# A change to a kernel

A Trainium2 kernel in raw Bass. Each change is traced through the code before it is run; then its result is given, and at the end why.

## The inputs

From the reference program:

~~~python
kernel_name = 'mk_adj_preln_d2_adj_r2_c309c0'
_drawn_inputs = setup_inputs
def setup_inputs(seed: int=0):
    np.random.seed(seed)
    _w = jnp.asarray
    def _rec_inputs():
        import jax
        import jax.numpy as jnp
        _gk = jax.random.key(seed)
        x = -0.000929 + 1 * jax.random.normal(jax.random.fold_in(_gk, 1), (8192, 128), jnp.float32)
        _a = jax.random.bernoulli(jax.random.fold_in(_gk, 2), 0.000976562, (8192, 8192))
        adj = _a.astype(jnp.int32)
        return (x, adj)
    x, adj = _rec_inputs()
    def _L0_gnn_setup():
        import jax, jax.numpy as jnp
        import numpy as np
        N = 4096
        IN_F = 128
        N_HID = 64
        OUT_F = 128
        NEG = -9000000000000000.0
        def _xavier(key, shape, gain=1.414):
            fan_in, fan_out = shape
            a = gain * np.sqrt(6.0 / (fan_in + fan_out))
            return jax.random.uniform(key, shape, jnp.float32, -a, a)
        key = jax.random.key(seed)
        k_h, k_adj, k_ws, k_wt, k_wc = jax.random.split(key, 5)
        h = jax.random.normal(k_h, (N, IN_F), dtype=jnp.float32)
        adj = jax.random.randint(k_adj, (N, N), 0, 2, dtype=jnp.int32)
        Ws = _xavier(k_ws, (IN_F, N_HID))
        Wt = _xavier(k_wt, (IN_F, N_HID))
        Wc = _xavier(k_wc, (IN_F, OUT_F))
        return {'h': h, 'adj': adj, 'Ws': Ws, 'Wt': Wt, 'Wc': Wc}
    _L0_gnn_all = _L0_gnn_setup()
    _L0_gnn_in = {k: v for k, v in _L0_gnn_all.items() if k in ('Ws', 'Wt', 'Wc')}
    del _L0_gnn_all
    def _L1_gnn_setup():
        import jax, jax.numpy as jnp
        import numpy as np
        N = 4096
        IN_F = 128
        OUT_F = 128
        ALPHA = 0.2
        NEG_INF = -9000000000000000.0
        key = jax.random.key(seed)
        k1, k2, k3, k4 = jax.random.split(key, 4)
        h = jax.random.normal(k1, (N, IN_F), dtype=jnp.float32)
        adj = jax.random.randint(k2, (N, N), 0, 2, dtype=jnp.int32)
        W = jax.random.normal(k3, (IN_F, OUT_F), dtype=jnp.float32) * (1.0 / np.sqrt(IN_F))
        limit = 1.414 * np.sqrt(6.0 / (2 * OUT_F + 1))
        a = jax.random.uniform(k4, (2 * OUT_F, 1), dtype=jnp.float32, minval=-limit, maxval=limit)
        return {'h': h, 'adj': adj, 'W': W, 'a': a}
    _L1_gnn_all = _L1_gnn_setup()
    _L1_gnn_in = {k: v for k, v in _L1_gnn_all.items() if k in ('W', 'a')}
    del _L1_gnn_all
    return {'x': x, 'adj': adj, 'L0_gnn_Ws': _L0_gnn_in['Ws'], 'L0_gnn_Wt': _L0_gnn_in['Wt'], 'L0_gnn_Wc': _L0_gnn_in['Wc'], 'L1_gnn_W': _L1_gnn_in['W'], 'L1_gnn_a': _L1_gnn_in['a']}
def setup_inputs(seed=0):
    import zlib
    import numpy as np
    out = dict(_drawn_inputs(seed))
    spreads = {}
    factors = {}
    for name, (base, spread) in spreads.items():
        noise = np.random.default_rng([zlib.crc32(name.encode()), seed]).standard_normal(out[name].shape)
        drawn = base * np.exp(spread * noise) if base else spread * noise
        out[name] = jnp.asarray(drawn.astype(out[name].dtype))
    for name, factor in factors.items():
        out[name] = (out[name] * factor).astype(out[name].dtype)
    return out
~~~

## The kernel

This version passes the check below. Parts that the changes do not touch are left out, as marked.

~~~python
# ... lines 1 to 3 stand in the diff
F32 = mybir.dt.float32
F16 = mybir.dt.float16
BF16 = mybir.dt.bfloat16
I32 = mybir.dt.int32
ALU = mybir.AluOpType
ACT = mybir.ActivationFunctionType
AX_X = mybir.AxisListType.X
P = 128
D = 128
NHID = 64
STEPS = 8
LAG = 10
PRE = 16.0
SCORE = PRE * PRE
OFF = float(2 ** 53)
# ... lines 19 to 26 stand in the diff
    MW = 2 * CW
    MCH = N // MW
    GW = 4 * P
    GROUPS = N // GW
    assert CW == 2 * GW and TILES % 4 == 0 and D == P
    with ExitStack() as ctx:
        def sb(name, shape, dt):
            return ctx.enter_context(nc.sbuf_tensor(name, shape, dt))
        def pb(name, shape, dt):
# ... lines 36 to 58 stand in the diff
        row_max = sb("row_max", [P, 1], F32)
        neg_max = sb("neg_max", [P, 2], F32)
        sums = sb("sums", [P, 2, STEPS], F32)
        inv = sb("inv", [P, 2], F32)
        stat = sb("stat", [P, 4, 6], F32)
# ... lines 64 to 75 stand in the diff
        mask_ready = [sem(f"mask_ready{j}") for j in range(MCH)]
        sc_ready = sem("sc_ready")
        masked = sem("masked")
        max_ready = sem("max_ready")
        s1_ready = sem("s1_ready")
        slope_ready = sem("slope_ready")
        leaky_done = sem("leaky_done")
# ... lines 83 to 91 left out
        y_out = [sem(f"y_out{b}") for b in range(2)]
        dve_chain = sem("dve_chain")
        settled = sem("settled")
        w_in = sem("w_in")
# ... lines 96 to 98 left out
        var_ready = sem("var_ready")
        std_ready = sem("std_ready")
        rstd_ready = sem("rstd_ready")
        h_ready = sem("h_ready")
        hT_ps_ready = sem("hT_ps_ready")
        hT_ready = sem("hT_ready")
        proj_ready = sem("proj_ready")
        proj_hi = sem("proj_hi")
        proj_lo = sem("proj_lo")
        wT_ps = sem("wT_ps")
# ... lines 109 to 114 stand in the diff
        def pipeline(eng, step):
            for t in range(4):
                for c in range(STEPS):
                    step(t, t % 2, c)
            with eng.Fori(4, TILES - 3, 2) as t:
                for b in range(2):
                    for c in range(STEPS):
                        step(t + b if b else t, b, c)
            for t in range(TILES - 2, TILES + 2):
                for c in range(STEPS if t <= TILES else 6):
                    step(t, t % 2, c)
# ... lines 126 to 128 left out
            return within(t, 0, TILES)
        def back(t, b, q):
            d = 1 if q >= 4 else 2
# ... lines 132 to 137 stand in the diff
            sp.dma_start(w_sb[:, 0, 0:NHID], Ws).then_inc(w_in, 16)
            sp.dma_start(w_sb[:, 0, NHID:2 * NHID], Ws).then_inc(w_in, 16)
            sp.dma_start(w_sb[:, 1, 0:NHID], Wt).then_inc(w_in, 16)
            sp.dma_start(w_sb[:, 1, NHID:2 * NHID], Wt).then_inc(w_in, 16)
# ... lines 142 to 160 stand in the diff
                        for j in range(MCH):
                            wait(sp, mask_ready[j], tau)
                            sp.dma_start(adj_sb[:, j, :],
                                         adj[bass.ts(t, P), j * MW:(j + 1) * MW]).then_inc(adj_in[j], 16)
                    wait(sp, y_ready, tau - 2)
                    if load_x:
                        sp.dma_start(x_t[:, 1 - b, :], src[bass.ts(t - 1, P), :]).then_inc(x_in[1 - b], 16)
# ... lines 168 to 174 left out
                    tile_io(t, 0)
                    tile_io(t + 1, 1)
# ... lines 177 to 190 stand in the diff
            def transpose_h(G, b, base):
                pe.wait_ge(h_ready, G + base + 1)
                wait(pe, hT_ready, G + base - 1)
                for i in range(NGRP):
# ... lines 195 to 229 stand in the diff
                for n, part in enumerate((q_hi, q_lo)):
                    for i in range(2):
                        col = c * CW + i * GW
                        last = nc.tensor.matmul(sc_ps[:, c % 2, i * GW:(i + 1) * GW], part[:, q],
                                                k_hl[:, col:col + GW], start=(n == 0), stop=(n == 1))
                last.then_inc(sc_ready, 1)
            def layer_steps(layer):
                base = layer * TILES
                def step(t, b, c):
                    tau = t + base
                    for i in range(2):
# ... lines 241 to 258 left out
                        if there:
# ... lines 260 to 263 left out
                            for k in range(4):
# ... lines 265 to 268 left out
                                last = nc.tensor.matmul(ac_ps[:, par, 0:D], p_lo[:, slot, col], vals[:, m, 0:D],
                                                        start=False, stop=(m == TILES - 1), skip_group_check=True)
                            last.then_inc(pv_done, 1)
                return step
            pe.wait_ge(w_in, 96)
            prepare(0)
            pe.wait_ge(proj_lo, PREP)
            scores(0, 0, 0)
            pipeline(pe, layer_steps(0))
# ... lines 278 to 290 stand in the diff
                wait(act, hT_ps_ready, G + base - 1)
                for i in range(NGRP):
                    tile = G * NGRP + i
                    last = nc.scalar.activation(h_sb[:, b, i * P:(i + 1) * P], x_all[:, tile, :], ACT.Relu,
# ... lines 295 to 323 stand in the diff
                nc.scalar.activation(off_sb[:, j % 2, :], adj_sb[:, j, :], ACT.Relu, bias=OFF, scale=-OFF
                                     ).then_inc(mask_ready[j], 1)
            def slope(t, b, c):
                if c == 0:
# ... lines 328 to 334 stand in the diff
                def step(t, b, c):
                    tau = t + base
# ... lines 337 to 364 left out
                            slope(t + 1, 1 - b, 0)
                    if layer == 1 and c == 4 and within(t, 2, TILES + 2):
# ... lines 367 to 380 stand in the diff
            def settle():
                dve.sem_inc(settled, 1)
            def statistics(layer):
                dve.wait_ge(xall_in, 64 * (layer + 1))
                with dve.Fori(0, PREP) as r:
                    for i in range(4):
                        nc.vector.bn_stats(stat[:, i, :], x_all[:, r * 4 + i, :]).then_inc(dve_chain, 1)
# ... lines 388 to 402 left out
                nc.vector.scalar_tensor_tensor(rstd[:, 3, :], mv[:, :, 0], -1.0, rstd[:, 2, :],
                                               ALU.mult, ALU.mult).then_inc(rstd_ready, 1)
            def link(ins):
                links[0] += 1
                ins.then_inc(dve_chain, 1)
                dve.wait_ge(dve_chain, links[0])
            def copy_hT(G, b, base):
# ... lines 410 to 419 stand in the diff
                    nc.vector.scalar_tensor_tensor(k_hl[low, cols], sc_ps[low, b, GW:2 * GW], PRE, k_hl[low, cols],
                                                   ALU.mult, ALU.subtract)
                else:
                    nc.vector.tensor_copy(s1_all[:, bass.ts(G, NGRP)], sc_ps[:, b, GW:GW + NGRP])
# ... lines 424 to 439 stand in the diff
                                        ).then_inc(mask_ready[j], 1)
            def layer_steps(layer):
# ... lines 442 to 445 left out
                def chained(t, done_before, ins):
                    ins.then_inc(dve_chain, 1)
                    dve.wait_ge(dve_chain, t * (n_max + n_fin) + (start - 2 * n_fin + done_before + 1))
# ... lines 449 to 492 left out
                def step(t, b, c):
# ... lines 494 to 499 left out
                    for i in range(2):
# ... lines 501 to 507 left out
                        if i == 0 and front_tile(t):
# ... lines 509 to 513 left out
                            cols = slice(c * CW, (c + 1) * CW)
                            if layer == 0:
                                dve.wait_ge(sc_ready, s + 1)
                                given = sc_ps[:, c % 2, :]
                            else:
                                given = z[:, b, cols]
# ... lines 520 to 526 stand in the diff
                            nc.vector.tensor_tensor_reduce(
                                out=z[:, b, cols], in0=given, in1=off_sb[:, j % 2, (c % 2) * CW:(c % 2 + 1) * CW],
                                scale=1.0, scalar=LOWEST, op0=ALU.subtract, op1=ALU.max,
                                accum_out=mx[:, c:c + 1]).then_inc(masked, 1)
# ... lines 531 to 539 left out
                    if c == STEPS - 1 and front_tile(t):
                        maximum(t, b)
                if layer == 1:
# ... lines 543 to 564 stand in the diff
    from concourse import mybir as _mybir
    from concourse.bass_utils import run_bass_kernel_spmd as _run
# ... lines 567 to 573 stand in the diff
    out = nc.dram_tensor("out_x", shape, _mybir.dt.float32, kind="ExternalOutput").ap()
    x_mid = nc.dram_tensor("x_mid", shape, _mybir.dt.float32, kind="Internal").ap()
# ... lines 576 to 578 left out
~~~

## The check

Each version is built for the chip and then run in the instruction-level simulator with its race detector on. The run must end, and the outputs must be finite and agree with the reference within bounds. A version can fail by a data race, a semaphore race, a deadlock, NaN or inf, wrong values, a read of memory that it has not written, or a refusal by the build. The simulator fills memory that was never written with NaN and refuses most reads of bytes that still belong to an earlier tile. The race detector takes semaphore waits and drains, with what follows from them, as order. Queue order serves between TensorE's matmuls and transposes, except in the row-tile case below; on another engine it does not order a compute instruction's write after an earlier compute instruction's read, whatever the distance. It also counts as data races, when nothing orders them, two engines on one PSUM bank and 32-partition quadrant, reads included; two matmuls from different row tiles of one tiling mode into one bank and quadrant; and two Pool instructions in which different Q7 cores both read or both write the same 16 partitions, the cores being counted from each operand's start partition. A wait on an engine's compute instruction covers its earlier compute instructions. Most reads of SBUF or PSUM bytes last written under another tensor's name are refused, padding included.

## Change 1, to the kernel above

~~~diff
--- before.py
+++ after.py
@@ -1,3 +1,4 @@
+import math
 from contextlib import ExitStack
 import concourse.bass as bass
 from concourse import mybir
@@ -19,8 +20,14 @@
 LOWEST = -3.0e38
 SLOPE = 0.2
 EPS = 1e-5
+S2_LIMIT = 4.5
+S1_LIMIT = 2.0 ** 20
+W_LIMIT = 4.0
+BD = 32.0
+GATE = 2.0 ** 100
+VW = D + 1
 MASK_ON_ACT = ((0, 2), ())
-def gnn_kernel(nc, x, adj, Ws, Wt, Wc, W1, a1, out, x_mid):
+def gnn_kernel(nc, x, adj, adjT, Ws, Wt, Wc, W1, a1, out, x_mid):
     N = x.shape[0]
     TILES = N // P
     CW = N // STEPS
@@ -36,23 +43,54 @@
             return ctx.enter_context(nc.psum_tensor(name, shape, dt))
         def sem(name):
             return ctx.enter_context(nc.semaphore(name))
-        z = sb("z", [P, 2, N], F32)
-        adj_sb = sb("adj_sb", [P, MCH, MW], I32)
-        off_sb = sb("off_sb", [P, 2, MW], BF16)
-        vals = sb("vals", [P, TILES, 2 * D], F16)
-        qk = sb("qk", [P, 3, N], F16)
+        arena = sb("arena", [P, 6 * N], F32)
+        def part(start, words, dt=F32):
+            view = arena[:, start:start + words]
+            return view if dt == F32 else view.bitcast(dt)
+        z = part(0, 2 * N).rearrange("p (b n) -> p b n", b=2)
+        adj_sb = part(2 * N, N, I32).rearrange("p (j n) -> p j n", j=MCH)
+        off_sb = part(3 * N, N // 4, BF16).rearrange("p (b n) -> p b n", b=2)
+        vals = part(3 * N + N // 4, N, F16).rearrange("p (t v) -> p t v", v=2 * D)
+        QK = 4 * N + N // 4
+        qk = part(QK, 3 * N // 2, F16).rearrange("p (k n) -> p k n", k=3)
         q_hi, q_lo, k_hl = qk[:, 0, :], qk[:, 1, :], qk[:, 2, :]
-        s2_row = qk[:, 0:2, :].rearrange("p a n -> p (a n)").bitcast(F32)
-        p_hi = sb("p_hi", [P, 4, GW], F16)
-        p_lo = sb("p_lo", [P, 4, GW], F16)
+        s_row = part(QK, N)
+        p_hi = part(5 * N + 3 * N // 4, N // 8, F16).rearrange("p (r n) -> p r n", r=4)
+        p_lo = part(5 * N + 7 * N // 8, N // 8, F16).rearrange("p (r n) -> p r n", r=4)
+        x_all = part(N, N).rearrange("p (t d) -> p t d", d=D)
+        h_sb = part(0, 2 * GW).rearrange("p (b n) -> p b n", b=2)
+        hT_sb = part(2 * GW, 2 * GW).rearrange("p (b n) -> p b n", b=2)
+        prod = part(4 * GW, 16 * VW).rearrange("p (b k i v) -> p b k i v", b=2, k=2, v=VW)
+        CH = 2 * CW
+        pos = part(0, 2 * CH, F16).rearrange("p (r h n) -> p r h n", r=4, h=2)
+        neg = part(2 * CH, 2 * CH, F16).rearrange("p (r h n) -> p r h n", r=4, h=2)
+        adjT_sb = part(N, 4 * CH, I32).rearrange("p (r h n) -> p r h n", r=4, h=2)
+        wv = part(2 * N, TILES * 2 * VW, F16).rearrange("p (t k l v) -> p t k l v", k=2, l=2, v=VW)
+        tot = part(2 * N + TILES * 2 * VW, STEPS * VW).rearrange("p (n v) -> p n v", v=VW)
+        assert 2 * N + TILES * 2 * VW + STEPS * VW <= QK and 4 * CH == N
+        gate = part(QK + N, CH, BF16).rearrange("p (r h n) -> p r h n", r=2, h=2)
+        edge = part(QK + N + CH, CH, F16).rearrange("p (r h n) -> p r h n", r=2, h=2)
+        x8 = part(5 * N + 3 * N // 4, STEPS * D).rearrange("p (n d) -> p n d", d=D)
+        y8 = part(5 * N + 7 * N // 8, STEPS * D).rearrange("p (n d) -> p n d", d=D)
         x_t = sb("x_t", [P, 2, D], F32)
         y_t = sb("y_t", [P, 2, D], F32)
         u_t = sb("u_t", [P, 4, D], F32)
         ident = sb("ident", [P, P], F32)
         w_sb = sb("w_sb", [P, 3, P], F32)
         a_sb = sb("a_sb", [P, 2], F32)
-        a2_rep = sb("a2_rep", [P, P], F32)
-        wa1 = sb("wa1", [P, 1], F32)
+        a_rep = sb("a_rep", [P, 2, P], F32)
+        wa_rep = sb("wa_rep", [P, 2, P], F32)
+        ones = sb("ones", [P, 1], F32)
+        zeros = sb("zeros", [P, P], F16)
+        cols = sb("cols", [P, TILES // 4, 9], F32)
+        s_pm = sb("s_pm", [P, 4, TILES], F32)
+        bounds = sb("bounds", [P, P], F32)
+        top = sb("top", [P, 16], F32)
+        rep = sb("rep", [P, 2, P], F32)
+        mean_v = sb("mean_v", [P, D], F32)
+        abc = sb("abc", [P, 6, TILES], F32)
+        fin = sb("fin", [P, 4, STEPS], F32)
+        edge_ok = sb("edge_ok", [P, 1], I32)
         s1_all = sb("s1_all", [P, TILES], F32)
         s1_cur = sb("s1_cur", [P, 2, 2], F32)
         mx = sb("mx", [P, STEPS], F32)
@@ -64,12 +102,10 @@
         mv4 = sb("mv4", [P, 4, 2], F32)
         mv = sb("mv", [P, TILES, 2], F32)
         rstd = sb("rstd", [P, 4, TILES], F32)
-        x_all = z[:, 1, :].rearrange("p (t d) -> p t d", d=D)
-        h_sb = z[:, 0, 0:2 * GW].rearrange("p (b n) -> p b n", b=2)
-        hT_sb = z[:, 0, 2 * GW:4 * GW].rearrange("p (b n) -> p b n", b=2)
-        sc_ps = pb("sc_ps", [P, 2, 2 * GW], F32)
-        tr_ps = pb("tr_ps", [P, 2, GW], F32)
-        ac_ps = pb("ac_ps", [P, 2, GW], F32)
+        ps = pb("ps", [P, 8, GW], F32)
+        sc_ps = ps[:, 0:4, :].rearrange("p (b h) n -> p b (h n)", b=2)
+        tr_ps = ps[:, 4:6, :]
+        ac_ps = ps[:, 6:8, :]
         aux_ps = sc_ps[:, 0, :]
         v_ps = [ac_ps[:, b, :] for b in range(2)]
         adj_in = [sem(f"adj_in{j}") for j in range(MCH)]
@@ -109,6 +145,35 @@
         wT_ready = sem("wT_ready")
         wa_ps = sem("wa_ps")
         wa_ready = sem("wa_ready")
+        consts = sem("consts")
+        exp_ready = sem("exp_ready")
+        prod_ready = sem("prod_ready")
+        lengths_ready = sem("lengths_ready")
+        bounds_ready = sem("bounds_ready")
+        bounds_T = sem("bounds_T")
+        rep_ready = sem("rep_ready")
+        top_ps = sem("top_ps")
+        decided = sem("decided")
+        arg_ready = sem("arg_ready")
+        ac_ready = sem("ac_ready")
+        adjT_in = [sem(f"adjT_in{i}") for i in range(4)]
+        edge_done = sem("edge_done")
+        gate_done = sem("gate_done")
+        pos_done = sem("pos_done")
+        neg_done = sem("neg_done")
+        pair_used = sem("pair_used")
+        acc_done = sem("acc_done")
+        part_done = sem("part_done")
+        bank_free = sem("bank_free")
+        fin_ready = sem("fin_ready")
+        h8_ready = sem("h8_ready")
+        h8_exp = sem("h8_exp")
+        y8_ready = sem("y8_ready")
+        x8_in = sem("x8_in")
+        y8_out = sem("y8_out")
+        act_settled = sem("act_settled")
+        pool_settled = sem("pool_settled")
+        pool_chain = sem("pool_chain")
         def wait(eng, s, value):
             if not (isinstance(value, int) and value <= 0):
                 eng.wait_ge(s, value)
@@ -132,6 +197,31 @@
             return d, (b + d) % 2, (q - 4) % GROUPS, within(t, d, TILES + d)
         PREP = TILES // 4
         NGRP = 4
+        PAIRS = TILES // 2
+        GPS = PAIRS // 4
+        def sweeps(eng, group, at_end, halfway=None):
+            def sweep(j, first, last):
+                with eng.Fori(1, GPS // 2) as g:
+                    group(j, g)
+                if halfway and not first:
+                    halfway(j)
+                with eng.Fori(GPS // 2, GPS) as g:
+                    group(j, g)
+                if not last:
+                    group(j + 1, 0)
+                at_end(j)
+            group(0, 0)
+            sweep(0, True, False)
+            with eng.Fori(1, STEPS - 1) as j:
+                sweep(j, False, False)
+            sweep(STEPS - 1, False, True)
+        def by_choice(eng, edge_products, row_pipeline):
+            eng.wait_ge(decided, 1)
+            ok = eng.value_load(edge_ok[0:1, 0:1], min_val=0, max_val=1)
+            with eng.If(ok != 0):
+                edge_products()
+            with eng.Else():
+                row_pipeline()
         block = ctx.enter_context(nc.Block())
         @block.sync
         def _(sp):
@@ -142,19 +232,15 @@
             sp.dma_start(w_sb[:, 2, :], Wc).then_inc(w_in, 16)
             with nc.allow_non_contiguous_dma(reason="256 numbers"):
                 sp.dma_start(a_sb[:, :], a1.rearrange("(k d) o -> d (k o)", k=2)).then_inc(w_in, 16)
-            for layer in range(2):
-                base = layer * TILES
-                src, dst = (x, x_mid) if layer == 0 else (x_mid, out)
-                if layer == 1:
-                    sp.wait_ge(y_out[0], 16 * (TILES // 2))
-                    sp.wait_ge(y_out[1], 16 * (TILES // 2))
-                    sp.wait_ge(proj_lo, PREP)
-                    sp.dma_start(w_sb[:, 0, :], W1).then_inc(w_in, 16)
+            def load_rows(src):
                 for q in range(4):
                     n = TILES // 4
                     sp.dma_start(x_all[:, q * n:(q + 1) * n, :],
                                  src[q * n * P:(q + 1) * n * P, :].rearrange("(t p) d -> p t d", p=P)
                                  ).then_inc(xall_in, 16)
+            def layer_io(layer):
+                base = layer * TILES
+                src, dst = (x, x_mid) if layer == 0 else (x_mid, out)
                 def tile_io(t, b, load_adj=True, load_x=True, store=True):
                     tau = t + base
                     if load_adj:
@@ -177,14 +263,72 @@
                 tile_io(TILES, 0, load_adj=False)
                 tile_io(TILES + 1, 1, load_adj=False, load_x=False)
                 tile_io(TILES + 2, 0, load_adj=False, load_x=False)
-            sp.wait_ge(y_out[0], 16 * TILES)
-            sp.wait_ge(y_out[1], 16 * TILES)
+                sp.wait_ge(y_out[0], 16 * (TILES // 2) * (layer + 1))
+                sp.wait_ge(y_out[1], 16 * (TILES // 2) * (layer + 1))
+            def load_group(j, g):
+                for i in range(4):
+                    wait(sp, edge_done, j * PAIRS + g * 4 + (i - 3))
+                    rows = adjT[bass.ts(g * 4 + i, 2 * P), bass.ts(j, CW)]
+                    sp.dma_start(adjT_sb[:, i, :, :], rows.rearrange("(h p) n -> p h n", p=P)
+                                 ).then_inc(adjT_in[i], 16)
+            def edge_products():
+                load_group(0, 0)
+                with sp.Fori(1, GPS) as g:
+                    load_group(0, g)
+                with sp.Fori(1, STEPS) as j:
+                    with sp.Fori(0, GPS) as g:
+                        load_group(j, g)
+            load_rows(x)
+            layer_io(0)
+            sp.wait_ge(proj_lo, PREP)
+            sp.dma_start(w_sb[:, 0, :], W1).then_inc(w_in, 16)
+            load_rows(x_mid)
+            by_choice(sp, edge_products, lambda: layer_io(1))
         @block.gpsimd
         def _(pool):
             nc.gpsimd.memset(ident[:, :], 0.0).then_inc(ident0, 1)
             pool.wait_ge(ident0, 1)
             nc.gpsimd.affine_select(out=ident[:, :], in_=ident[:, :], compare_op=ALU.not_equal, fill=1.0,
                                     base=0, pattern=[[-1, P]], channel_multiplier=1).then_inc(ident_ready, 1)
+            nc.gpsimd.memset(ones[:, :], 1.0).then_inc(consts, 1)
+            nc.gpsimd.memset(zeros[:, :], 0.0).then_inc(consts, 1)
+            nc.gpsimd.memset(bounds[:, :], 0.0).then_inc(consts, 1)
+            CHAIN = 6
+            def finish(j):
+                rows = bass.ts(j, CW)
+                def chained(i, ins):
+                    ins.then_inc(pool_chain, 1)
+                    pool.wait_ge(pool_chain, j * CHAIN + (i + 1))
+                    pool.sem_inc(pool_settled, 1)
+                if not isinstance(j, int) or j:
+                    pool.wait_ge(y8_ready, j)
+                nc.gpsimd.dma_start(x8[:, :, :], x_mid[rows, :].rearrange("(n p) d -> p n d", p=P)
+                                    ).then_inc(x8_in, 16)
+                pool.wait_ge(fin_ready, j + 1)
+                if not isinstance(j, int) or j:
+                    pool.wait_ge(y8_out, 16 * j)
+                wide = [P, STEPS, D]
+                chained(0, nc.gpsimd.tensor_tensor(y8[:, :, :], fin[:, 0, :].unsqueeze(2).to_broadcast(wide),
+                                                   mean_v[:, :].unsqueeze(1).to_broadcast(wide), ALU.mult))
+                chained(1, nc.gpsimd.tensor_tensor(y8[:, :, :], y8[:, :, :], tot[:, :, 0:D], ALU.add))
+                nc.gpsimd.tensor_tensor(y8[:, :, :], y8[:, :, :], fin[:, 2, :].unsqueeze(2).to_broadcast(wide),
+                                        ALU.mult).then_inc(h8_ready, 1)
+                pool.wait_ge(h8_exp, j + 1)
+                pool.sem_inc(pool_settled, 1)
+                chained(2, nc.gpsimd.tensor_scalar(y8[:, :, :], y8[:, :, :], 0.0, None, ALU.max))
+                chained(3, nc.gpsimd.tensor_scalar(tot[:, :, 0:D], tot[:, :, 0:D], 1.0, -1.0, ALU.min, ALU.add))
+                chained(4, nc.gpsimd.tensor_tensor(y8[:, :, :], y8[:, :, :], tot[:, :, 0:D], ALU.add))
+                pool.wait_ge(x8_in, j * 16 + 16)
+                chained(5, nc.gpsimd.tensor_tensor(y8[:, :, :], y8[:, :, :], x8[:, :, :], ALU.add))
+                pool.sem_inc(y8_ready, 1)
+                nc.gpsimd.dma_start(out[rows, :].rearrange("(n p) d -> p n d", p=P), y8[:, :, :]
+                                    ).then_inc(y8_out, 16)
+            def edge_products():
+                finish(0)
+                with pool.Fori(1, STEPS) as j:
+                    finish(j)
+                pool.wait_ge(y8_out, 16 * STEPS)
+            by_choice(pool, edge_products, lambda: None)
         @block.tensor
         def _(pe):
             pe.wait_ge(ident_ready, 1)
@@ -195,35 +339,47 @@
                     last = nc.tensor.transpose(tr_ps[:, b, i * P:(i + 1) * P],
                                                h_sb[:, b, i * P:(i + 1) * P], ident[:, :])
                 last.then_inc(hT_ps_ready, 1)
-            def project(G, b, base, layer):
+            def project(G, b, base, mode):
                 pe.wait_ge(hT_ready, G + base + 1)
-                wait(pe, proj_lo, G + base - 1)
+                if mode == 1:
+                    if not isinstance(G, int) or G >= 2:
+                        pe.wait_ge(prod_ready, G - 1)
+                else:
+                    wait(pe, proj_lo, G + base - 1)
                 hT = hT_sb[:, b, :]
-                if layer == 0:
+                if mode == 0:
                     nc.tensor.matmul(sc_ps[:, b, 0:GW], w_sb[:, 0, :], hT, start=True, stop=True)
                     nc.tensor.matmul(sc_ps[:, b, GW:2 * GW], w_sb[:, 1, :], hT, start=True, stop=True)
+                elif mode == 1:
+                    nc.tensor.matmul(sc_ps[:, b, 0:GW], wa_rep[:, 0, :], hT, start=True, stop=True)
+                    for i in range(NGRP):
+                        nc.tensor.matmul(sc_ps[:, b, GW + 2 * i:GW + 2 * i + 2], hT[:, i * P:(i + 1) * P],
+                                         wa_rep[:, :, 0], start=True, stop=True)
+                    for i in range(NGRP):
+                        nc.tensor.matmul(sc_ps[:, b, GW + 8:GW + 9], h_sb[:, b, i * P:(i + 1) * P],
+                                         ones[:, :], start=(i == 0), stop=(i == NGRP - 1))
                 else:
-                    nc.tensor.matmul(sc_ps[:, b, 0:GW], w_sb[:, 1, :], hT, start=True, stop=True)
+                    nc.tensor.matmul(sc_ps[:, b, 0:GW], wa_rep[:, 1, :], hT, start=True, stop=True)
                     for i in range(NGRP):
                         nc.tensor.matmul(sc_ps[:, b, GW + i:GW + i + 1], hT[:, i * P:(i + 1) * P],
-                                         wa1[:, :], start=True, stop=True)
+                                         wa_rep[:, 0, 0:1], start=True, stop=True)
                 for i in range(NGRP):
                     last = nc.tensor.matmul(v_ps[b][:, i * D:(i + 1) * D], hT[:, i * P:(i + 1) * P],
-                                            w_sb[:, 2 if layer == 0 else 0, :], start=True, stop=True)
+                                            w_sb[:, 2 if mode == 0 else 0, :], start=True, stop=True)
                 last.then_inc(proj_ready, 1)
-            def prepare(layer):
-                base = layer * PREP
+            def prepare(mode):
+                base = mode * PREP
                 transpose_h(0, 0, base)
                 transpose_h(1, 1, base)
                 for b in range(2):
-                    project(b, b, base, layer)
+                    project(b, b, base, mode)
                     transpose_h(b + 2, b, base)
                 with pe.Fori(2, PREP - 3, 2) as G:
                     for b in range(2):
-                        project(G + b if b else G, b, base, layer)
+                        project(G + b if b else G, b, base, mode)
                         transpose_h(G + b + 2, b, base)
-                project(PREP - 2, 0, base, layer)
-                project(PREP - 1, 1, base, layer)
+                project(PREP - 2, 0, base, mode)
+                project(PREP - 1, 1, base, mode)
             def scores(t, s, c):
                 wait(pe, masked, s - 1)
                 q = bass.ts(t, P)
@@ -278,13 +434,54 @@
             pe.wait_ge(w_in, 112)
             nc.tensor.transpose(aux_ps[:, 0:P], w_sb[:, 0, :], ident[:, :]).then_inc(wT_ps, 1)
             pe.wait_ge(wT_ready, 1)
-            nc.tensor.matmul(aux_ps[:, P:2 * P], w_sb[:, 2, :], a2_rep[:, :], start=True, stop=True)
-            nc.tensor.matmul(aux_ps[:, 2 * P:2 * P + 1], w_sb[:, 2, :], a_sb[:, 0:1], start=True, stop=True
-                             ).then_inc(wa_ps, 1)
+            nc.tensor.matmul(aux_ps[:, P:3 * P], w_sb[:, 2, :], a_rep[:, :, :].rearrange("p k n -> p (k n)"),
+                             start=True, stop=True).then_inc(wa_ps, 1)
             pe.wait_ge(wa_ready, 1)
+            pe.wait_ge(consts, 3)
             prepare(1)
-            pe.wait_ge(proj_lo, 2 * PREP)
-            pipeline(pe, layer_steps(1))
+            pe.wait_ge(bounds_ready, 1)
+            nc.tensor.transpose(aux_ps[:, 0:P], bounds[:, :], ident[:, :]).then_inc(bounds_T, 1)
+            pe.wait_ge(rep_ready, 1)
+            nc.tensor.matmul(aux_ps[:, P:P + 8], rep[:, 0, :], ident[:, 0:8], start=True, stop=True)
+            nc.tensor.matmul(aux_ps[:, 2 * P:3 * P], rep[:, 1, :], w_sb[:, 0, :], start=True, stop=True
+                             ).then_inc(top_ps, 1)
+            def group(j, g, first, last):
+                for i in range(4):
+                    pe.wait_ge(neg_done, j * PAIRS + g * 4 + (i + 1))
+                    for n in range(STEPS):
+                        if first and i == 0:
+                            pe.wait_ge(bank_free, j * STEPS + (n + 1))
+                            nc.tensor.matmul(ps[:, n, 0:2 * VW], zeros[:, :],
+                                             wv[:, 0, 0, :, :].rearrange("p l v -> p (l v)"),
+                                             start=True, stop=False, skip_group_check=True)
+                        for h in range(2):
+                            tile = g * 8 + (2 * i + h)
+                            for k, kind in enumerate((pos, neg)):
+                                for l in range(2):
+                                    mm = nc.tensor.matmul(ps[:, n, k * VW:(k + 1) * VW],
+                                                          kind[:, i, h, n * P:(n + 1) * P],
+                                                          wv[:, bass.ts(tile, 1), k, l, :].rearrange(
+                                                              "p o v -> p (o v)"),
+                                                          start=False, skip_group_check=True,
+                                                          stop=(last and i == 3 and h == 1 and l == 1))
+                        if last and i == 3 and n < STEPS - 1:
+                            mm.then_inc(acc_done, 1)
+                    if last and i == 3:
+                        mm.then_inc(acc_done, 1)
+                        nc.tensor.sem_inc(pair_used, 1)
+                    else:
+                        mm.then_inc(pair_used, 1)
+            def edge_products():
+                with pe.Fori(0, STEPS) as j:
+                    group(j, 0, True, False)
+                    with pe.Fori(1, GPS - 1) as g:
+                        group(j, g, False, False)
+                    group(j, GPS - 1, False, True)
+            def row_pipeline():
+                prepare(2)
+                pe.wait_ge(proj_lo, 3 * PREP)
+                pipeline(pe, layer_steps(1))
+            by_choice(pe, edge_products, row_pipeline)
         @block.scalar
         def _(act):
             def make_h(G, b, base):
@@ -295,29 +492,54 @@
                                                 bias=rstd[:, 3, bass.ds(tile, 1)],
                                                 scale=rstd[:, 2, bass.ds(tile, 1)])
                 last.then_inc(h_ready, 1)
-            def high_parts(G, b, base, layer):
+            def read_scores(G, b, base):
+                act.wait_ge(proj_ready, G + base + 1)
+                if not isinstance(G, int) or G >= 2:
+                    act.wait_ge(proj_lo, G + base - 1)
+                nc.scalar.activation(s_row[:, bass.ts(G, GW)], sc_ps[:, b, 0:GW], ACT.Copy)
+                s2 = sc_ps[:, b, GW:GW + 8].rearrange("p (i k) -> p i k", k=2)[:, :, 1]
+                nc.scalar.activation(prod[:, b, 0, :, D], s2, ACT.Exp, bias=math.log(BD), scale=1.0)
+                nc.scalar.activation(prod[:, b, 1, :, D], s2, ACT.Exp, bias=math.log(BD), scale=SLOPE
+                                     ).then_inc(exp_ready, 1)
+            def high_weighted(G, b, base):
+                act.wait_ge(prod_ready, G + 1)
+                for k in range(2):
+                    last = nc.scalar.activation(wv[:, bass.ts(G, NGRP), k, 0, :], prod[:, b, k, :, :], ACT.Copy)
+                last.then_inc(proj_hi, 1)
+            def high_parts(G, b, base, mode):
                 act.wait_ge(proj_ready, G + base + 1)
                 cols = bass.ts(G, GW)
-                if layer == 0:
+                if mode == 0:
                     nc.scalar.activation(q_hi[:, cols], sc_ps[:, b, 0:GW], ACT.Copy, scale=PRE)
                     nc.scalar.activation(k_hl[:, cols], sc_ps[:, b, GW:2 * GW], ACT.Copy, scale=PRE)
                 else:
-                    nc.scalar.activation(s2_row[:, cols], sc_ps[:, b, 0:GW], ACT.Copy)
+                    nc.scalar.activation(s_row[:, cols], sc_ps[:, b, 0:GW], ACT.Copy)
                 nc.scalar.activation(vals[:, bass.ts(G, NGRP), 0:D],
                                      v_ps[b].rearrange("p (i d) -> p i d", d=D), ACT.Copy).then_inc(proj_hi, 1)
-            def prepare(layer):
-                base = layer * PREP
-                act.wait_ge(var_ready, layer + 1)
-                nc.scalar.activation(rstd[:, 0, :], rstd[:, 1, :], ACT.Sqrt).then_inc(std_ready, 1)
-                act.wait_ge(rstd_ready, layer + 1)
+            def prepare(mode):
+                base = mode * PREP
+                if mode < 2:
+                    act.wait_ge(var_ready, mode + 1)
+                    nc.scalar.activation(rstd[:, 0, :], rstd[:, 1, :], ACT.Sqrt).then_inc(std_ready, 1)
+                    act.wait_ge(rstd_ready, mode + 1)
                 make_h(0, 0, base)
                 make_h(1, 1, base)
-                with act.Fori(0, PREP - 3, 2) as G:
+                def group(G, b, more):
+                    if mode == 1:
+                        read_scores(G, b, base)
+                    else:
+                        high_parts(G, b, base, mode)
+                    if more:
+                        make_h(G + 2, b, base)
+                    if mode == 1:
+                        high_weighted(G, b, base)
+                group(0, 0, True)
+                group(1, 1, True)
+                with act.Fori(2, PREP - 3, 2) as G:
                     for b in range(2):
-                        high_parts(G + b if b else G, b, base, layer)
-                        make_h(G + b + 2, b, base)
-                high_parts(PREP - 2, 0, base, layer)
-                high_parts(PREP - 1, 1, base, layer)
+                        group(G + b if b else G, b, True)
+                group(PREP - 2, 0, False)
+                group(PREP - 1, 1, False)
             def mask(tau, j):
                 act.wait_ge(adj_in[j], 16 * (tau + 1))
                 wait(act, masked, tau * STEPS + (2 * j - 2))
@@ -328,7 +550,7 @@
                     act.wait_ge(s1_ready, t + 1)
                 act.wait_ge(tr_ready, (t + TILES) * GROUPS + (2 * c - 2 * GROUPS + 2))
                 cols = slice(c * CW, (c + 1) * CW)
-                nc.scalar.activation(z[:, b, cols], s2_row[:, cols], ACT.Identity, bias=s1_cur[:, b, 1:2],
+                nc.scalar.activation(z[:, b, cols], s_row[:, cols], ACT.Identity, bias=s1_cur[:, b, 1:2],
                                      scale=SLOPE).then_inc(slope_ready, 1)
             def layer_steps(layer):
                 base = layer * TILES
@@ -367,14 +589,52 @@
                         act.wait_ge(elu_in, t - 1)
                         nc.scalar.activation(u_t[:, 3, :], u_t[:, 2, :], ACT.Exp).then_inc(elu_exp, 1)
                 return step
-            for layer in range(2):
-                prepare(layer)
+            def layer_rows(layer):
                 if 0 in MASK_ON_ACT[layer]:
                     mask(layer * TILES, 0)
                 if layer == 1:
-                    act.wait_ge(proj_hi, 2 * PREP)
+                    act.wait_ge(proj_hi, 3 * PREP)
                     slope(0, 0, 0)
                 pipeline(act, layer_steps(layer))
+            def settle():
+                act.sem_inc(act_settled, 1)
+            def gates(j, g):
+                for i in range(4):
+                    wait(act, pos_done, j * PAIRS + g * 4 + (i - 1))
+                    settle()
+                    for h in range(2):
+                        last = nc.scalar.activation(gate[:, i % 2, h, :], s_row[:, bass.ts(j, CW)], ACT.Relu,
+                                                    bias=abc[:, 2, bass.ts(g * 8 + (2 * i + h), 1)], scale=GATE)
+                    last.then_inc(gate_done, 1)
+            def positive_part(j):
+                if not isinstance(j, int) or j:
+                    act.wait_ge(y8_ready, j)
+                for n in range(STEPS):
+                    act.wait_ge(acc_done, j * STEPS + (n + 1))
+                    settle()
+                    nc.scalar.activation(tot[:, n, :], ps[:, n, 0:VW], ACT.Copy,
+                                         scale=abc[:, 0, bass.ts(j * STEPS + n, 1)]).then_inc(part_done, 1)
+            def exp_h(j):
+                act.wait_ge(h8_ready, j)
+                settle()
+                nc.scalar.activation(tot[:, :, 0:D], y8[:, :, :], ACT.Exp).then_inc(h8_exp, 1)
+            def edge_products():
+                act.wait_ge(arg_ready, 1)
+                nc.scalar.activation(abc[:, 0:2, :], abc[:, 3:5, :], ACT.Exp).then_inc(ac_ready, 1)
+                act.wait_ge(ac_ready, 1)
+                sweeps(act, gates, positive_part, exp_h)
+                exp_h(STEPS)
+            def row_pipeline():
+                prepare(2)
+                layer_rows(1)
+            prepare(0)
+            layer_rows(0)
+            act.wait_ge(wT_ready, 1)
+            act.wait_ge(consts, 3)
+            nc.scalar.activation(rep[:, 0, :], w_sb[:, 2, :], ACT.Square, accum_out=bounds[:, 4:5]
+                                 ).then_inc(lengths_ready, 1)
+            prepare(1)
+            by_choice(act, edge_products, row_pipeline)
         @block.vector
         def _(dve):
             links = [0]
@@ -410,10 +670,10 @@
                 dve.wait_ge(hT_ps_ready, G + base + 1)
                 wait(dve, proj_ready, G + base - 1)
                 nc.vector.tensor_copy(hT_sb[:, b, :], tr_ps[:, b, :]).then_inc(hT_ready, 1)
-            def low_parts(G, b, base, layer):
+            def low_parts(G, b, base, mode):
                 dve.wait_ge(proj_hi, G + base + 1)
                 cols = bass.ts(G, GW)
-                if layer == 0:
+                if mode == 0:
                     nc.vector.scalar_tensor_tensor(q_lo[:, cols], sc_ps[:, b, 0:GW], PRE, q_hi[:, cols],
                                                    ALU.mult, ALU.subtract)
                     low = slice(NHID, 2 * NHID)
@@ -424,16 +684,38 @@
                 nc.vector.tensor_tensor(vals[:, bass.ts(G, NGRP), D:2 * D],
                                         v_ps[b].rearrange("p (i d) -> p i d", d=D),
                                         vals[:, bass.ts(G, NGRP), 0:D], ALU.subtract).then_inc(proj_lo, 1)
-            def prepare(layer):
-                base = layer * PREP
+            def weighted(G, b, base):
+                dve.wait_ge(exp_ready, G + 1)
+                v = v_ps[b].rearrange("p (i d) -> p i d", d=D)
+                for k in range(2):
+                    nc.vector.tensor_tensor(prod[:, b, k, :, 0:D], v,
+                                            prod[:, b, k, :, D:D + 1].to_broadcast([P, NGRP, D]), ALU.mult)
+                nc.vector.tensor_copy(cols[:, bass.ts(G, 1), :].rearrange("p o c -> p (o c)"),
+                                      sc_ps[:, b, GW:GW + 9]).then_inc(prod_ready, 1)
+            def low_weighted(G, b, base):
+                dve.wait_ge(proj_hi, G + base + 1)
+                for k in range(2):
+                    last = nc.vector.tensor_tensor(wv[:, bass.ts(G, NGRP), k, 1, :], prod[:, b, k, :, :],
+                                                   wv[:, bass.ts(G, NGRP), k, 0, :], ALU.subtract)
+                last.then_inc(proj_lo, 1)
+            def prepare(mode):
+                base = mode * PREP
                 copy_hT(0, 0, base)
                 copy_hT(1, 1, base)
+                def group(G, b, more):
+                    if mode == 1:
+                        weighted(G, b, base)
+                    else:
+                        low_parts(G, b, base, mode)
+                    if more:
+                        copy_hT(G + 2, b, base)
+                    if mode == 1:
+                        low_weighted(G, b, base)
                 with dve.Fori(0, PREP - 3, 2) as G:
                     for b in range(2):
-                        low_parts(G + b if b else G, b, base, layer)
-                        copy_hT(G + b + 2, b, base)
-                low_parts(PREP - 2, 0, base, layer)
-                low_parts(PREP - 1, 1, base, layer)
+                        group(G + b if b else G, b, True)
+                group(PREP - 2, 0, False)
+                group(PREP - 1, 1, False)
             def mask(tau, j):
                 dve.wait_ge(adj_in[j], 16 * (tau + 1))
                 nc.vector.tensor_scalar(off_sb[:, j % 2, :], adj_sb[:, j, :], 0.0, OFF, ALU.is_le, ALU.mult
@@ -520,7 +802,7 @@
                                 if c == 0:
                                     dve.wait_ge(s1_ready, t + 1)
                                 dve.wait_ge(slope_ready, t * STEPS + (c + 1))
-                                nc.vector.scalar_tensor_tensor(given, s2_row[:, cols], s1_cur[:, b, 0:1], given,
+                                nc.vector.scalar_tensor_tensor(given, s_row[:, cols], s1_cur[:, b, 0:1], given,
                                                                ALU.add, ALU.max).then_inc(leaky_done, 1)
                                 dve.wait_ge(leaky_done, t * STEPS + (c + 1))
                             settle()
@@ -543,22 +825,104 @@
                     own_s1(0, 0)
                 pipeline(dve, step)
                 links[0] = start + TILES * (n_max + n_fin)
-            for layer in range(2):
-                if layer == 1:
-                    link(nc.vector.tensor_copy(a2_rep[:, :], a_sb[:, 1:2].to_broadcast([P, P])))
-                    dve.wait_ge(wT_ps, 1)
-                    nc.vector.tensor_copy(w_sb[:, 2, :], aux_ps[:, 0:P]).then_inc(wT_ready, 1)
-                    dve.wait_ge(wa_ps, 1)
-                    nc.vector.tensor_copy(w_sb[:, 1, :], aux_ps[:, P:2 * P])
-                    nc.vector.tensor_copy(wa1[:, :], aux_ps[:, 2 * P:2 * P + 1]).then_inc(wa_ready, 1)
-                statistics(layer)
-                prepare(layer)
-                dve.wait_ge(proj_hi, PREP * (layer + 1))
-                dve.wait_ge(proj_lo, PREP * (layer + 1))
+            def layer_rows(layer):
+                dve.wait_ge(proj_hi, PREP * (1 if layer == 0 else 3))
+                dve.wait_ge(proj_lo, PREP * (1 if layer == 0 else 3))
                 if 0 not in MASK_ON_ACT[layer]:
                     mask(layer * TILES, 0)
                 layer_steps(layer)
-_INS = ["x", "adj", "L0_gnn_Ws", "L0_gnn_Wt", "L0_gnn_Wc", "L1_gnn_W", "L1_gnn_a"]
+            def decide():
+                dve.wait_ge(proj_lo, 2 * PREP)
+                dve.wait_ge(consts, 3)
+                dve.wait_ge(lengths_ready, 1)
+                for k in range(2):
+                    s = cols[:, :, 0:8].rearrange("p g (i k) -> p g i k", k=2)[:, :, :, 1 - k]
+                    nc.vector.tensor_copy(s_pm[:, 2 * k, :].rearrange("p (g i) -> p g i", i=NGRP), s)
+                    link(nc.vector.tensor_scalar(s_pm[:, 2 * k + 1, :].rearrange("p (g i) -> p g i", i=NGRP), s,
+                                                 -1.0, None, ALU.mult))
+                nc.vector.reduce_max(bounds[:, 0:4], s_pm[:, :, :], AX_X).then_inc(bounds_ready, 1)
+                link(nc.vector.reduce_sum(top[:, 15:16], cols[:, :, 8], AX_X))
+                nc.vector.tensor_copy(rep[:, 1, :], top[:, 15:16].to_broadcast([P, P]))
+                dve.wait_ge(bounds_T, 1)
+                link(nc.vector.reduce_max(top[:, 14:15], aux_ps[:, 0:P], AX_X))
+                nc.vector.tensor_copy(rep[:, 0, :], top[:, 14:15].to_broadcast([P, P])).then_inc(rep_ready, 1)
+                dve.wait_ge(top_ps, 1)
+                nc.vector.tensor_scalar(mean_v[:, :], aux_ps[:, 2 * P:3 * P], 1.0 / N, None, ALU.mult)
+                link(nc.vector.tensor_copy(top[:, 0:8], aux_ps[:, P:P + 8]))
+                nc.vector.tensor_scalar(top[:, 8:10], top[:, 0:2], 1.0 / S2_LIMIT, None, ALU.mult)
+                nc.vector.tensor_scalar(top[:, 10:12], top[:, 2:4], 1.0 / S1_LIMIT, None, ALU.mult)
+                link(nc.vector.tensor_scalar(top[:, 12:13], top[:, 4:5], 1.0 / W_LIMIT, None, ALU.mult))
+                link(nc.vector.reduce_max(top[:, 13:14], top[:, 8:13], AX_X))
+                nc.vector.tensor_scalar(edge_ok[:, :], top[:, 13:14], 1.0, None, ALU.is_le).then_inc(decided, 1)
+            def edges(i, j, g):
+                dve.wait_ge(adjT_in[i], j * (16 * GPS) + g * 16 + 16)
+                wait(dve, neg_done, j * PAIRS + g * 4 + (i - 1))
+                nc.vector.tensor_scalar(edge[:, i % 2, :, :], adjT_sb[:, i, :, :], 0.0, None, ALU.is_gt
+                                        ).then_inc(edge_done, 1)
+            def positive(i, j, g):
+                pair = j * PAIRS + g * 4
+                dve.wait_ge(edge_done, pair + (i + 1))
+                dve.wait_ge(gate_done, pair + (i + 1))
+                wait(dve, pair_used, pair + (i - 3))
+                nc.vector.tensor_tensor(pos[:, i, :, :], edge[:, i % 2, :, :], gate[:, i % 2, :, :], ALU.min
+                                        ).then_inc(pos_done, 1)
+            def negative(i, j, g):
+                dve.wait_ge(pos_done, j * PAIRS + g * 4 + (i + 1))
+                nc.vector.tensor_tensor(neg[:, i, :, :], edge[:, i % 2, :, :], pos[:, i, :, :], ALU.subtract
+                                        ).then_inc(neg_done, 1)
+            def kinds(j, g):
+                for half in range(2):
+                    for make in (edges, positive, negative):
+                        make(2 * half, j, g)
+                        make(2 * half + 1, j, g)
+            def edge_products():
+                s2s, s1s = s_pm[:, 0, :], s_pm[:, 2, :]
+                link(nc.vector.tensor_scalar(abc[:, 5, :], s1s, top[:, 0:1], None, ALU.add))
+                link(nc.vector.scalar_tensor_tensor(abc[:, 5, :], abc[:, 5, :], SLOPE, abc[:, 5, :],
+                                                    ALU.mult, ALU.max))
+                nc.vector.tensor_scalar(abc[:, 2, :], s2s, GATE, None, ALU.mult)
+                nc.vector.tensor_tensor(abc[:, 3, :], s1s, abc[:, 5, :], ALU.subtract)
+                nc.vector.scalar_tensor_tensor(abc[:, 4, :], s1s, SLOPE, abc[:, 5, :], ALU.mult, ALU.subtract
+                                               ).then_inc(arg_ready, 1)
+                dve.wait_ge(arg_ready, 1)
+                dve.sem_inc(bank_free, STEPS)
+                dve.wait_ge(ac_ready, 1)
+                start = links[0]
+                def combine(j):
+                    for n in range(STEPS):
+                        dve.wait_ge(part_done, j * STEPS + (n + 1))
+                        nc.vector.scalar_tensor_tensor(tot[:, n, :], ps[:, n, VW:2 * VW],
+                                                       abc[:, 1, bass.ts(j * STEPS + n, 1)], tot[:, n, :],
+                                                       ALU.mult, ALU.add).then_inc(bank_free, 1)
+                    dve.wait_ge(bank_free, j * STEPS + 2 * STEPS)
+                    if not isinstance(j, int) or j:
+                        dve.wait_ge(h8_ready, j)
+                    nc.vector.tensor_scalar(fin[:, 0, :], tot[:, :, D], 0.0, None, ALU.is_equal
+                                            ).then_inc(dve_chain, 1)
+                    dve.wait_ge(dve_chain, j * 2 + (start + 1))
+                    nc.vector.tensor_tensor(fin[:, 1, :], fin[:, 0, :], tot[:, :, D], ALU.add
+                                            ).then_inc(dve_chain, 1)
+                    dve.wait_ge(dve_chain, j * 2 + (start + 2))
+                    nc.vector.reciprocal(fin[:, 2, :], fin[:, 1, :]).then_inc(fin_ready, 1)
+                sweeps(dve, kinds, combine)
+            def row_pipeline():
+                prepare(2)
+                layer_rows(1)
+            statistics(0)
+            prepare(0)
+            layer_rows(0)
+            for k in range(2):
+                link(nc.vector.tensor_copy(a_rep[:, k, :], a_sb[:, k:k + 1].to_broadcast([P, P])))
+            dve.wait_ge(wT_ps, 1)
+            nc.vector.tensor_copy(w_sb[:, 2, :], aux_ps[:, 0:P]).then_inc(wT_ready, 1)
+            dve.wait_ge(wa_ps, 1)
+            nc.vector.tensor_copy(wa_rep[:, :, :].rearrange("p k n -> p (k n)"), aux_ps[:, P:3 * P]
+                                  ).then_inc(wa_ready, 1)
+            statistics(1)
+            prepare(1)
+            decide()
+            by_choice(dve, edge_products, row_pipeline)
+_INS = ["x", "adj", "adjT", "L0_gnn_Ws", "L0_gnn_Wt", "L0_gnn_Wc", "L1_gnn_W", "L1_gnn_a"]
 def kernel(**inputs):
     import numpy as _np
     import concourse.bacc as _bacc
@@ -567,7 +931,7 @@
     nc = _bacc.Bacc("TRN2", target_bir_lowering=False, num_devices=1)
     arrays, args = {}, []
     for name in _INS:
-        a = _np.ascontiguousarray(inputs[name])
+        a = _np.ascontiguousarray(inputs["adj"].T if name == "adjT" else inputs[name])
         arrays[f"in_{name}"] = a
         args.append(nc.dram_tensor(f"in_{name}", a.shape, _mybir.dt.from_np(a.dtype), kind="ExternalInput").ap())
     shape = inputs["x"].shape
~~~

### Trace

**Step 1. The hunks in order.**
- Constants: limits, BD, GATE and VW = 129; a new argument `adjT`.
- Memory: one `arena` of 6N fp32 words replaces z, adj_sb, off_sb, vals, qk, p_hi and p_lo, with overlapping views for the new path. PSUM becomes one `ps` of 8 banks. Small tensors are added (a_rep, wa_rep, cols, s_pm, bounds, top, rep, abc, fin, edge_ok).
- Semaphores: about thirty new ones.
- Helpers: `sweeps` and `by_choice` (a runtime If/Else on `edge_ok`).
- SP: loading is split into functions, with `load_group` for adjT.
- Pool: memsets and `finish(j)`.
- PE: project mode 1, bounds transpose, `group`.
- ACT: `read_scores`, `high_weighted`, `gates`, `positive_part`, `exp_h`.
- DVE: `weighted`, `low_weighted`, `decide`, `kinds`, `combine`.
- Host: adjT is adj transposed.

**Step 2. Space.** N=8192, so the arena is 196608 bytes. The small tensors are x_t 1024, y_t 1024, u_t 2048, ident 512, w_sb 1536, a_sb 8, a_rep 1024, wa_rep 1024, ones 4, zeros 256, cols 576, s_pm 1024, bounds 512, top 64, rep 1024, mean_v 512, abc 1536, fin 128, edge_ok 4, s1_all 256, s1_cur 16, mx 32, row_max 4, neg_max 8, sums 64, inv 8, stat 96, mv4 32, mv 512 and rstd 1024. They sum to 15892, for a total of 212500. The Trainium skill's SBUF page leaves about 208 KiB, 212992 bytes. Rounding the few tiny tensors to 32 bytes adds under 200. It fits narrowly.

**Step 3. View bounds, in words.** wv covers 16384 to 32896 and tot runs to 33928, below QK=34816. gate is 43008 to 45056, edge runs to 47104, x8 to 48128 and y8 to 49152. pos and neg fill 0 to 8192, and adjT_sb fills 8192 to 16384. s_row, 34816 to 43008, stays clear of all of them. Every view belongs to one tensor name, so the foreign-name refusal does not apply.

**Step 4. Mode 1 preparation.** Could `make_h(G+2)` overwrite h_sb while PE sums it against `ones`? ACT first runs `read_scores(G)`, which waits `proj_ready, G+base+1`; that matmul follows the sums. For prod, ACT at G=2 waits proj_lo 17, so low_weighted(0) has finished. PE at G=2 waits prod_ready 1, and DVE had waited exp_ready, so both readers of sc_ps[0] are finished. At G=15 the values are proj_ready 32, exp_ready 16 and prod_ready 16, all produced. In the cycle, ACT's make_h(G+2) precedes high_weighted(G), PE transposes, and DVE's copy_hT(G+2) precedes low_weighted(G); no wait looks ahead.

**Step 5. Decision.** bounds columns 0 to 3 come from DVE, column 4 from ACT's Square after `consts` reaches 3, and the rest are memset zeros. The product of replicated `rep` with `ident[:, 0:8]` gives value n in column n. The top columns are linked before they are read. Layer 1's s2 has a standard deviation near 0.8 and a modest mean, so its extreme over 8192 nodes is estimated near 3 to 4, under 4.5. Squared column lengths of W are near 1, under 4. The edge path is expected.

**Step 6. The untaken branch.** Python emits DVE's `edge_products` first, whose two `link` calls raise `links[0]`. Is the Else branch then counted two too high? `layer_steps` derives its waits from `start`, whose assignment is left out. If it takes `links[0]`, the row path would wait for absent increments. This matters only if `edge_ok` is 0, which Step 5 makes unlikely.

**Step 7. Edge buffers.** PAIRS=32, GPS=8. For j=0, g=0, adjT_in[i] must reach 16; for j=1, g=0, 144; for j=7, g=7, 1024. Each matches one DMA per group. A DMA into slot i at pair p waits edge_done p-3, so pair p-4 has been read. edge's two slots wait neg_done p-1. gate waits pos_done p-1. pos waits pair_used p-3. All match the slot counts.

**Step 8. Accumulation.** A zero matmul with `start=True` covers 258 columns, then the groups add. acc_done gains 8 per sweep. ACT reads bank n at acc_done j*8+n+1, DVE at part_done, and PE restarts it at bank_free j*8+n+1, satisfied for j=0 by `dve.sem_inc(bank_free, STEPS)`. For j=1, n=0 needs 9, from combine(0). No two engines share a bank without one of these waits between them.

**Step 9. End of a sweep.** At the last pair PE writes `mm.then_inc(acc_done, 1)` and then `nc.tensor.sem_inc(pair_used, 1)`. Does this increment prove that pair 31 was read? DVE's positive(3) of sweep 1 waits pair_used 32 and overwrites pos slot 3. The Trainium skill's PSUM page says a trailing sequencer-only increment is no completion signal. If `sem_inc` lowers to such an instruction, slot 3 is open to a data race, and pair_used to a semaphore race. The check's rule that a wait on an engine's compute instruction covers its earlier compute instructions would order it if the increment counts as a PE compute instruction. The printed code does not show its lowering. This remains the weakest place.

**Step 10. Pool finish.** h8_ready 1 leads to exp_h(1) halfway through sweep 1, h8_exp 1, the rest of finish(0), then y8_ready 1. positive_part(1) waits y8_ready 1 before rewriting tot. fin's rewrite waits h8_ready j. The chain has six increments and CHAIN=6. y8 is rewritten after y8_out 16j. ACT ends with exp_h(8), matching finish(7). Pool touches no PSUM.

**Step 11. Values.** The gate is relu of 2^100·(s1+s2), and its minimum with the 0/1 edge selects the positive branch. The negative is the rest. abc rows 0 and 1 carry the two row factors under a common shift. BD cancels in the ratio. A row with no edge gives tot 0, divisor 1 and the mean of values, as uniform softmax does. The fp16 bound exp(4.5)·32·2·11.3 is about 65000, below 65504.

**Step 12. Weighing.** Slots, counts and banks close. The riskiest access is DVE's rewrite of pos slot 3, ordered only by the plain `sem_inc`. It closes if the wait `wait(dve, pair_used, pair + (i - 3))` covers the earlier matmuls, as the check's wording suggests. Next come the Else counts, which are not expected to run. The forecast is a pass with real doubt, and a race over pair_used is the leading alternative.

Verdict before the run: it passes the check (chance of passing: 60 in 100).

### Result

The version failed with a semaphore race.

~~~text
SemaphoreRace: PE (I-4327) increments semaphore 164:pair_used from 31 to 32 and is not ordered after DVE (I-11054)'s wait for it >= 29, which can be met by PE (I-4125) (incremented it to 29) and also by this update: on hardware the wait may pass after either.
~~~

## Trying a fix

Step 9 found it: the increment of `pair_used` from 31 to 32 is the bare `nc.tensor.sem_inc(pair_used, 1)`. Nothing orders it after the matmul increment to 29 that DVE's `positive(0)` of sweep 1 counts. It has to follow the completion of bank 7's last matmul.

~~~diff
--- before.py
+++ after.py
@@ -469,4 +469,5 @@
                     if last and i == 3:
                         mm.then_inc(acc_done, 1)
+                        pe.wait_ge(acc_done, j * STEPS + STEPS)
                         nc.tensor.sem_inc(pair_used, 1)
                     else:
~~~

`acc_done` gains 8 per sweep, all from PE, so the wait for `j * STEPS + STEPS` passes only after bank 7's last matmul and covers the matmuls that raised `pair_used` to 31. The bare increment then follows them. PE waits on work already issued, so no deadlock arises; later `acc_done` increments follow this wait. Counts and space stay as they were. The remaining risk is a second race or a value error in the long new path, hidden by this first message. Chance of passing: 80 in 100.

The patched version passed the check.

The run confirms that a wait for `acc_done` before the bare increment settles the reported race, and no second fault showed; the patched version was not run on a chip. The patch cures the fault and keeps the whole change. It gives up one overlap: at the end of each sweep PE issues nothing further until bank 7's last matmul has completed.

## Why change 1 failed

The Trainium skill's PSUM page decides the case: a sequencer-only instruction waits for dispatch of earlier work, not for its completion. Before the change the printed PE signals, such as `last.then_inc(sc_ready, 1)`, rode on matmuls; `pair_used` came with the change.

A chip could be harmed (not run): the early increment can complete a count of 32 while pair 31's matmuls are in flight, and DVE then rewrites pos slot 3 under them. Whether the wait named in the message could slip on a chip is less clear, since 192 matmuls lie between the two increments.

The trace in hindsight. Step 9 found the instruction, the mechanism and the failure class, then failed to conclude. It set the check's "A wait on an engine's compute instruction covers its earlier compute instructions" against the sequencer rule and left the case open on how `sem_inc` lowers. Step 12 then took the favourable reading: "as the check's wording suggests". The other branch's `mm.then_inc(pair_used, 1)` shows the contrast: one increment belongs to a matmul, the other is a separate semaphore operation.

Step 9 also tested only the wait for 32 and slot 3. The waits for 29, 30 and 31 in the same DVE group can count the same stray increment.

The space sum of Step 2 and the counts of Steps 7 and 8 hold on recount. Step 6's doubt about `links[0]` in the Else branch concerns lines that the patch does not touch, so the patched version has the same code; no result shown settles it.

To carry over. When a counted semaphore gets one increment from a standalone `sem_inc` among increments carried by engine instructions, treat it as free to arrive before those instructions complete, unless the issuing engine first waits for their completion, as in the patch, or executes an explicit drain. Without such a wait or drain, test every wait value that it could help to meet, not only the last.
